# A change to a kernel

A Trainium2 kernel in raw Bass. Each change is traced through the code before it is run; then its result is given, and at the end why.

## The inputs

From the reference program:

~~~python
kernel_name = 'mk_lm_tower_d2_tok_ids1024_r4_63945b'
~~~

The reference program's inputs, by name, type and shape:

~~~text
x: int32 [16, 128]
L0_tok_domain_map: int32 [50257]
L0_tok_emb_table: float32 [50257, 256]
L0_tok_W_exp: float32 [8, 32, 256]
L0_tok_W_proj: float32 [8, 256, 32]
L0_attn_W_dq: float32 [128, 256]
L0_attn_W_uq: float32 [256, 128]
L0_attn_W_dkv: float32 [128, 256]
L0_attn_W_uk: float32 [256, 128]
L0_attn_W_uv: float32 [256, 128]
L0_attn_W_o: float32 [256, 256]
L0_ffn_gate_w: float32 [256, 8]
L0_ffn_gate_b: float32 [8]
L0_ffn_expert_w: float32 [8, 256, 256]
L0_ffn_expert_b: float32 [8, 256]
L1_attn_conv_w: float32 [256, 4]
L1_attn_in_w: float32 [64, 256]
L1_attn_in_b: float32 [64]
L1_attn_dt_w: float32 [16, 256]
L1_attn_dt_b: float32 [16]
L1_attn_tr_w: float32 [64, 16]
L1_attn_out_w: float32 [256, 64]
L1_attn_out_b: float32 [256]
L1_ffn_w_gate: float32 [704, 256]
L1_ffn_w_up: float32 [704, 256]
L1_ffn_w_down: float32 [256, 704]
~~~

## The kernel

This version passes the check below. Parts that the changes do not touch are left out, as marked.

~~~python
import concourse.bass as bass
from concourse import mybir
from contextlib import ExitStack
F32 = mybir.dt.float32
BF16 = mybir.dt.bfloat16
I32 = mybir.dt.int32
ALU = mybir.AluOpType
ACT = mybir.ActivationFunctionType
AX = mybir.AxisListType
SEQS = 16
T = 128
D = 256
KD = D // 128
DOMAINS = 8
EXPAND = 32
LATENT = 128
HEADS = 16
HS = D // HEADS
GROUP = 32
QUARTERS = 4
HPQ = HEADS // QUARTERS
EXPERTS = 8
EPQ = EXPERTS // QUARTERS
STATE = 64
RANK = 16
TAPS = 4
INNER = 704
KI = 6
BLOCK = 16
LN_EPS = 1e-5
THRESHOLD = 0.1
MASKED = -1e30
PAIRS = SEQS // 2
EXPONENT_BITS = 0x7F800000
HALF_BIT = 0x00400000
MAGIC = float(2 ** 22)
GU_TILES = 2 * INNER // 128
FIRST_PIECE = 24
FIRST_COPY = 116
DRIVE_STEPS = 16
TIE_DOWN = 1.0 + 2.0 ** -22
def tower(nc, ids, domain_map, emb_table, w_expand, w_project, w_dq, w_uqT, w_dq_rows, w_dkv,
# ... lines 43 to 45 left out
    with ctx:
        def sb(name, shape, dt=F32):
            return ctx.enter_context(nc.sbuf_tensor(name, shape, dt))
        def sem(name):
            return ctx.enter_context(nc.semaphore(name))
        def sems(name, count):
            return [sem(f"{name}{k}") for k in range(count)]
# ... lines 53 to 58 left out
        ident = sb("ident", [128, 128])
# ... lines 60 to 64 left out
        wexp_sb = sb("wexp_sb", [128, KD, D])
        wproj_sb = sb("wproj_sb", [128, KD, D])
# ... lines 67 to 100 left out
        xT = sb("xT", [128, 2, KD, T])
        e_tok = sb("e_tok", [T, 2, D])
        eT = sb("eT", [128, 2, KD, T])
# ... lines 104 to 108 left out
        v_aug = sb("v_aug", [T, 2, HEADS, HS + 1])
        neg_max = sb("neg_max", [T, 2, HEADS])
        probs = sb("probs", [T, 2, HEADS, T])
        probsT = sb("probsT", [T, 2, HEADS, T])
# ... lines 113 to 115 left out
        n2T = sb("n2T", [128, 2, KD, T])
# ... lines 117 to 145 left out
        psum = ctx.enter_context(nc.psum_tensor("psum", [128, 8, 512], F32))
        pq = psum[:, 0:4, :]
        pback = [psum[:, 4 + u, :] for u in (0, 1)]
        pfront = [psum[:, 6 + u, :] for u in (0, 1)]
# ... lines 150 to 167 left out
        baseT_done, xT_ready = sem("baseT_done"), sem("xT_ready")
        expand_done, masked = sem("expand_done"), sem("masked")
        maskT_done, eT_ready = sem("maskT_done"), sem("eT_ready")
        proj_done, h1_done = sem("proj_done"), sem("h1_done")
# ... lines 172 to 177 left out
        v_done, v_ready = sem("v_done"), sem("v_ready")
        s_done, s_max, p_ready = sems("s_done", 4), sems("s_max", 4), sems("p_ready", 4)
        pt_done, pt_ready = sems("pt_done", 4), sems("pt_ready", 4)
        y_done, y_rsum, y_scaled, h2_done = sem("y_done"), sem("y_rsum"), sem("y_scaled"), sem("h2_done")
        xn2T_done, n2T_ready = sem("xn2T_done"), sem("n2T_ready")
# ... lines 183 to 191 left out
        delta_done, d_stored = sem("delta_done"), sem("d_stored")
# ... lines 193 to 202 left out
        block = ctx.enter_context(nc.Block())
        def head_of(g, j):
            return HPQ * QUARTERS // 2 * (j // 2) + 2 * g + j % 2
        def wait(eng, s, value):
            if isinstance(value, int) and value <= 0:
                return
            eng.wait_ge(s, value)
        def wait_apart(eng, s, value):
            if not isinstance(value, int):
                eng.wait_ge(s, 1)
            eng.wait_ge(s, value)
        def counts(eng, i):
            if isinstance(i, int):
                return 2 * i, [2 * i + 1, 2 * i + 2]
            return eng.snap(2 * i), [eng.snap(2 * i + 1), eng.snap(2 * i + 2)]
        def count(eng, i, u, ahead=0):
            return 2 * i + u + ahead + 1 if isinstance(i, int) else eng.snap(2 * i + (u + ahead + 1))
        def over_steps(eng, step):
            step(0, 0, 4)
            step(0, 1, 4)
            with eng.Fori(1, PAIRS - 2) as i:
                step(i, 0, 4)
                step(i, 1, 4)
            step(PAIRS - 2, 0, 3)
            step(PAIRS - 2, 1, 2)
            step(PAIRS - 1, 0, 1)
            step(PAIRS - 1, 1, 0)
        def flat_of(tensor):
            return tensor[:] if len(tensor.shape) == 2 else tensor[:].rearrange("p k n -> p (k n)")
        def later(eng, n, by):
            return n + by if isinstance(n, int) else eng.snap(n + by)
        def seq(tensor, i, u):
            if isinstance(i, int):
                return tensor[:, 2 * i + u, :]
            return tensor[:, bass.ds(2 * i + u, 1), :].rearrange("p s d -> p (s d)")
        def over_pairs(eng, body):
            body(-1, front=True, back=False)
            body(0, front=True, back=True)
            with eng.Fori(1, PAIRS - 1) as i:
                body(i, front=True, back=True)
            body(PAIRS - 1, front=False, back=True)
# ... lines 244 to 267 left out
        ATTENTION_LOADS = 10
# ... lines 269 to 293 left out
        def _(pool):
            def gather(pair):
                for b in (2 * pair, 2 * pair + 1):
                    for dst, table in ((hidden[:, b, :], emb_table), (dom_i[:, b:b + 1], domain_map)):
                        pool.indirect_dma_start(
                            out=dst, out_offset=None, in_=table,
                            in_offset=bass.IndirectOffsetOnAxis(ap=ids_sb[:, b:b + 1], axis=0)
                        ).then_inc(gathered[min(pair, 2)], 16)
            pool.wait_ge(ids_loaded, 16)
            gather(0)
            pool.memset(ident[:], 1.0).then_inc(pool_set, 1)
            pool.memset(ident_bf[:], 1.0).then_inc(pool_set, 1)
            pool.memset(causal_bf[:], 0.0).then_inc(pool_set, 1)
# ... lines 307 to 315 left out
            pool.affine_select(out=causal_bf[:], in_=causal_bf[:], compare_op=ALU.is_ge, fill=MASKED,
                               base=0, pattern=[[0, HPQ], [-1, 128]], channel_multiplier=1).then_inc(masks_set, 1)
            def rstd_of(k, u, n):
                pool.wait_ge(ln_aggr[k], n)
                pool.tensor_tensor(rstd[:, k, u, :], meanvar[:, k, u, 1:2], ln_eps_col[:],
                                   ALU.add).then_inc(ln_eps[k], 1)
                pool.wait_ge(ln_eps[k], n)
                pool.tensor_tensor(rstd[:, k, u, :], rstd[:, k, u, :], minus_half[:],
                                   ALU.pow).then_inc(ln_rstd[k], 1)
            def body(i, front, back):
# ... lines 326 to 328 left out
                if front:
                    if isinstance(i, int):
                        pool.wait_ge(gathered[i + 1], 64)
                    for u in (0, 1):
                        wait(pool, baseT_done, fbefore)
                        pool.tensor_copy(x_tok[:, u, :], seq(hidden, i + 1, u)).then_inc(base_copied, 1)
                if not back:
# ... lines 336 to 377 left out
            def states(i, u, n):
                wait(pool, outp_done, later(pool, n, -2))
                g, p = ((x[:, :, 2 * i + u] if isinstance(i, int)
                         else x[:, :, bass.ds(2 * i + u, 1)].rearrange("p t s -> p (t s)"))
                        for x in (gated_all, proj_all))
                pool.tensor_tensor(stT[0:STATE, u, :], g, p, ALU.add).then_inc(st_ready, 1)
            def rescale(values, scales, dst, given, n):
                v3, d3 = (x.rearrange("p (b e) -> p b e", e=BLOCK) for x in (values, dst))
                pool.tensor_tensor(d3, v3, scales.unsqueeze(2).to_broadcast(list(v3.shape)),
                                   ALU.mult).then_inc(given, 1)
            def x_rescaled(u, n):
                pool.wait_ge(qx[8], n)
                wait(pool, xqT_done, later(pool, n, -2))
                rescale(xa[:, u, :], xsc[:, u, 1, :], xq[:, u, :], qx[9], n)
            def h_rescaled(u, n):
                pool.wait_ge(qh[8], n)
                wait(pool, hqT_done[1], later(pool, n, -2))
                rescale(hm[:, u, :], hsc[:, u, 1, :], hq[:, u, :], qh[9], n)
            pool.wait_ge(silu_done, T)
# ... lines 397 to 405 left out
            def step(i, u, left):
                if left >= 3:
                    rstd_of(3, 1 - u, count(pool, i, u, 3))
                if left >= 4:
                    states(i + 2, u, count(pool, i, u, 4))
                if left >= 2:
                    x_rescaled(u, count(pool, i, u, 2))
                h_rescaled(u, count(pool, i, u))
            over_steps(pool, step)
        @block.tensor
        def _(pe):
            mm = nc.tensor.matmul
            pe.wait_ge(a_weights, 16 * ATTENTION_LOADS)
            for k in range(KD):
                last = mm(pfront[0][:, 0:LATENT], wuq_sb[:, k, :], wuk_sb[:, k, :],
                          start=(k == 0), stop=(k == KD - 1))
            last.then_inc(prep_pe, 1)
            for k in range(KD):
                last = mm(pback[0][:, 0:D], wuv_sb[:, k, :], woT_sb[:, k, :],
                          start=(k == 0), stop=(k == KD - 1))
            last.then_inc(prep_pe, 1)
            pe.wait_ge(prep_copied, 1)
            mm(pfront[1][:, 0:D], uk_prod[:], wdqr_sb[:], start=True, stop=True).then_inc(prep_pe, 1)
            pe.wait_ge(masks_set, 3)
            def transposes(bank, src, rows=T, chunks=KD):
                for k in range(chunks):
                    last = nc.tensor.transpose(bank[:, k * 128:k * 128 + rows], src[:, k * 128:(k + 1) * 128],
                                               ident[:])
                return last
            def body(i, front, back):
                before, n = counts(pe, i) if back else (None, None)
                fbefore, fn = counts(pe, i + 1) if front else (None, None)
                def scores(u):
                    for g in range(QUARTERS):
                        if u == 0:
                            wait(pe, moe_read[g], before)
                        else:
                            pe.wait_ge(p_ready[g], n[0])
                        if g == 0:
                            pe.wait_ge(q_ready, n[u])
                            pe.wait_ge(k_ready, n[u])
                        for j in range(HPQ):
                            last = mm(pq[:, g, j * T:(j + 1) * T], qT[g * GROUP:(g + 1) * GROUP, u, j // 2, :],
                                      kT[g * GROUP:(g + 1) * GROUP, u, j % 2, j // 2, :], start=(j == 0),
                                      stop=False, skip_group_check=True)
                        last = mm(pq[:, g, :], ident_bf[:], causal_bf[:].rearrange("p h q -> p (h q)"),
                                  start=False, stop=True, skip_group_check=True)
                        last.then_inc(s_done[g], 1)
                def attend(u):
                    def transpose_quarter(g):
                        pe.wait_ge(p_ready[g], n[u])
                        if u == 0:
                            pe.wait_ge(p_ready[g], n[1])
                        else:
                            pe.wait_ge(pt_ready[g], n[0])
                        for j in range(HPQ):
                            last = nc.tensor.transpose(pq[:, g, j * T:(j + 1) * T], probs[:, u, HPQ * g + j, :],
                                                       ident[:])
                        last.then_inc(pt_done[g], 1)
                    def values_quarter(g):
                        pe.wait_ge(pt_ready[g], n[u])
                        if g == 0:
                            pe.wait_ge(v_ready, n[u])
                            wait(pe, d_stored, before)
                        for j in range(HPQ):
                            h = head_of(g, j)
                            last = mm(pback[u][:, h * (HS + 1):(h + 1) * (HS + 1)], probsT[:, u, HPQ * g + j, :],
                                      v_aug[:, u, h, :], start=True, stop=True)
                        return last
                    transpose_quarter(0)
                    transpose_quarter(1)
                    for g in range(QUARTERS):
                        if g + 2 < QUARTERS:
                            transpose_quarter(g + 2)
                        last = values_quarter(g)
                    last.then_inc(y_done, 1)
                def gate_input(u):
                    if isinstance(i, int) and 2 * i + u == 0:
                        pe.wait_ge(a_rest, 16 * (len(a_loads) - ATTENTION_LOADS))
                    pe.wait_ge(ln_norm[1], n[u])
                    transposes(pback[u], n2_tok[:, u, :]).then_inc(xn2T_done, 1)
                def gate(u):
                    pe.wait_ge(n2T_ready, n[u])
                    mm(pback[u][:, 0:EXPERTS], ones_row[:], gateb_sb[:], start=True, stop=False)
                    for k in range(KD):
                        last = mm(pback[u][:, 0:EXPERTS], n2T[:, u, k, :], gatew_sb[:, k, :],
                                  start=False, stop=(k == KD - 1))
                    last.then_inc(gate_done, 1)
                def experts(u, g):
                    if u == 0:
                        pe.wait_ge(pt_ready[g], n[1])
                    else:
                        pe.wait_ge(moe_read[g], n[0])
                    for k in range(KD):
                        last = mm(pq[:, g, :], n2T[:, u, k, :],
                                  expw_sb[:, k, EPQ * g:EPQ * (g + 1), :].rearrange("p e n -> p (e n)"),
                                  start=(k == 0), stop=(k == KD - 1))
                    last.then_inc(moe_done[g], 1)
                def gate_transposed(u):
                    pe.wait_ge(w_ready, n[u])
                    nc.tensor.transpose(pback[u][0:EXPERTS, 0:T], g_w[:, u, :], ident[:]).then_inc(wT_done, 1)
                def expert_bias(u):
                    pe.wait_ge(wT_ready, n[u])
                    mm(pback[u][:, 0:D], wT[:, u, :], expb_sb[:], start=True, stop=True).then_inc(bias_done, 1)
                def recurrence_transposed(u):
                    pe.wait_ge(ln_norm[2], n[u])
                    transposes(pback[u], n3_tok[:, u, :]).then_inc(xn3T_done, 1)
                def recurrence_inputs(u):
                    if isinstance(i, int) and 2 * i + u == 0:
                        pe.wait_ge(dve_set, 6)
                    pe.wait_ge(n3T_ready, n[u])
                    now = [(TAPS - 1, k) for k in range(KD)]
                    steps = [now[0]] + [(j, k) for j in range(TAPS - 1) for k in range(KD)] + [now[1]]
                    for x, (j, k) in enumerate(steps):
                        m = STATE + RANK if j == TAPS - 1 else STATE
                        last = mm(pback[u][0:m, 0:T], intap[:, j, k, 0:m], n3T[:, u, k, j:j + T],
                                  start=(x == 0), stop=(x == len(steps) - 1), skip_group_check=True)
                    last.then_inc(in_done, 1)
                def delta(u):
                    pe.wait_ge(dt_ready, n[u])
                    pe.wait_ge(p_stored, n[u])
                    mm(pback[u][0:STATE, 0:T], trw_sb[STATE:, :], dt_act[STATE:, u, :],
                       start=True, stop=True).then_inc(delta_done, 1)
                def heads(u, ready, w, x, done):
                    pe.wait_ge(ready, fn[u])
                    for c in range(KD):
                        last = mm(pfront[u][:, c * T:(c + 1) * T], w[:, c * 128:(c + 1) * 128], x,
                                  start=True, stop=True)
                    last.then_inc(done, 1)
                def values(u):
                    pe.wait_ge(k_ready, fn[u])
                    mm(pfront[u][:, 0:D], latT[:, u, 1, :], veff_sb[:], start=True, stop=True).then_inc(v_done, 1)
                if front:
                    for u in (0, 1):
                        pe.wait_ge(base_copied, fn[u])
                        wait(pe, v_ready, fbefore)
                        transposes(pfront[u], x_tok[:, u, :]).then_inc(baseT_done, 1)
                if back:
                    scores(0)
                if front:
                    for u in (0, 1):
                        pe.wait_ge(xT_ready, fn[u])
                        for k in range(KD):
                            last = mm(pfront[u][:, 0:D], xT[:, u, k, :], wexp_sb[:, k, :],
                                      start=(k == 0), stop=(k == KD - 1))
                        last.then_inc(expand_done, 1)
                if back:
                    scores(1)
                if front:
                    for u in (0, 1):
                        pe.wait_ge(masked, fn[u])
                        transposes(pfront[u], e_tok[:, u, :]).then_inc(maskT_done, 1)
                if back:
                    attend(0)
                if front:
                    for u in (0, 1):
                        pe.wait_ge(eT_ready, fn[u])
                        for k in range(KD):
                            last = mm(pfront[u][:, 0:D], eT[:, u, k, :], wproj_sb[:, k, :],
                                      start=(k == 0), stop=(k == KD - 1))
                        last.then_inc(proj_done, 1)
                if back:
                    attend(1)
                    gate_input(0)
                if front:
                    for u in (0, 1):
                        pe.wait_ge(ln_norm[0], fn[u])
                        transposes(pfront[u], n_tok[:, u, :]).then_inc(xnT_done, 1)
                if back:
                    gate(0)
                    experts(0, 0)
                    experts(0, 1)
                    experts(0, 2)
                    gate_transposed(0)
                    gate_input(1)
                    experts(0, 3)
                    expert_bias(0)
                    gate(1)
                if front:
                    for u in (0, 1):
                        pe.wait_ge(nT_ready, fn[u])
                        for half_no, w in enumerate((wdq_sb, wdkv_sb)):
                            for k in range(KD):
                                last = mm(pfront[u][:, half_no * T:(half_no + 1) * T], w[:, k, :], nT[:, u, k, :],
                                          start=(k == 0), stop=(k == KD - 1))
                        last.then_inc(lat_done, 1)
                if back:
                    experts(1, 0)
                    experts(1, 1)
                    experts(1, 2)
                    gate_transposed(1)
                    recurrence_transposed(0)
                    experts(1, 3)
                    expert_bias(1)
                    recurrence_inputs(0)
# ... lines 601 to 624 left out
            for m in range(GU_TILES):
                bank = job % QUARTERS
                if job >= QUARTERS:
                    pe.wait_ge(wt_copied, job - QUARTERS + 1)
                for k in range(KD):
                    last = nc.tensor.transpose(pq[:, bank, k * 128:(k + 1) * 128],
                                               wgu_raw[:, m, k * 128:(k + 1) * 128], ident[:])
                last.then_inc(wt_pe, 1)
                job += 1
            pe.wait_ge(w_fp4, 2)
            for k in range(KI):
                bank = job % QUARTERS
                pe.wait_ge(wt_copied, job - QUARTERS + 1)
                rows = min(128, INNER - 128 * k)
                for m in range(KD):
                    last = nc.tensor.transpose(pq[0:rows, bank, m * 128:(m + 1) * 128],
                                               wd_raw[:, m, k * 128:k * 128 + rows], ident[:])
                last.then_inc(wt_pe, 1)
                job += 1
            pe.wait_ge(wt_copied, job)
            def outp(u, n):
                pe.wait_ge(st_ready, n)
                if isinstance(n, int) and n <= 3:
                    wait(pe, h4_done, n - 1)
                else:
                    pe.wait_ge(xqT_ready, later(pe, n, -2))
                mm(poutp, stT[:, u, :], outw_sb[:], start=True, stop=True).then_inc(outp_done, 1)
            def x_transposed(u, n, outputs):
                pe.wait_ge(qx[9], n)
                pe.wait_ge(h4_done, outputs)
                transposes(pxT, xq[:, u, :]).then_inc(xqT_done, 1)
            def gate_up(u, n):
                pe.wait_ge(xqT_ready, n)
                for c in range(3):
                    c0, c1 = c * 512, min((c + 1) * 512, 2 * INNER)
                    for k in range(KD):
                        last = mm(pgu[u][:, c0:c1], xqT[:, u, k, :], wguT[:, k, c0:c1],
                                  start=(k == 0), stop=(k == KD - 1))
                last.then_inc(gu_done, 1)
            def down(u, n, between):
# ... lines 665 to 672 left out
                between()
                wait(pe, res_ready, later(pe, n, -1))
                for k in range(KI):
                    rows = min(128, INNER - 128 * k)
# ... lines 677 to 688 left out
            def step(i, u, left):
                if left >= 1:
                    gate_up(1 - u, count(pe, i, u, 1))
                if left >= 2:
                    x_transposed(u, count(pe, i, u, 2), SEQS if left == 2 else count(pe, i, u, 3))
                down(u, count(pe, i, u), lambda: outp(u, count(pe, i, u, 4)) if left >= 4 else None)
            over_steps(pe, step)
        @block.scalar
        def _(act):
            def copy(dst, src, s, **kw):
                nc.scalar.activation(dst, src, ACT.Copy, **kw).then_inc(s, 1)
            act.wait_ge(prep_pe, 1)
            copy(uk_prod[:], pfront[0][:, 0:LATENT], prep_copied)
            act.wait_ge(prep_pe, 2)
            copy(veff_sb[:], pback[0][:, 0:D], prep_copied)
            act.wait_ge(prep_pe, 3)
            copy(keff_sb[:], pfront[1][:, 0:D], prep_copied)
            act.wait_ge(parity_step, 2)
            def body(i, front, back):
                before, n = counts(act, i) if back else (None, None)
                fbefore, fn = counts(act, i + 1) if front else (None, None)
                def exps(u):
                    for g in range(QUARTERS):
                        act.wait_ge(s_max[g], n[u])
                        if g == 0:
                            wait(act, pt_done[3], before)
                        for j in range(HPQ):
                            h = HPQ * g + j
                            last = nc.scalar.activation(probs[:, u, h, :], pq[:, g, j * T:(j + 1) * T], ACT.Exp,
                                                        bias=neg_max[:, u, h:h + 1])
                        last.then_inc(p_ready[g], 1)
                def probs_out(u, g):
                    act.wait_ge(pt_done[g], n[u])
                    copy(probsT[:, u, HPQ * g:HPQ * (g + 1), :].rearrange("p h q -> p (h q)"),
                         pq[:, g, :], pt_ready[g])
                def gate_input(u):
                    act.wait_ge(xn2T_done, n[u])
                    copy(n2T[:, u].rearrange("p k t -> p (k t)"), pback[u][:, 0:D], n2T_ready)
                def gate(u):
                    act.wait_ge(gate_max, n[u])
                    nc.scalar.activation(g_exp[:, u, :], pback[u][:, 0:EXPERTS], ACT.Exp,
                                         bias=g_small[:, u, 0:1], accum_out=g_small[:, u, 1:2]).then_inc(gate_exp, 1)
                def gate_transposed(u):
                    act.wait_ge(wT_done, n[u])
                    copy(wT[:, u, :], pback[u][0:EXPERTS, 0:T], wT_ready)
                def recurrence_transposed(u):
                    act.wait_ge(xn3T_done, n[u])
                    copy(n3T[:, u, :, TAPS - 1:], pback[u][:, 0:D].rearrange("p (k t) -> p k t", k=KD), n3T_ready)
                def recurrence_inputs(u):
                    act.wait_ge(in_done, n[u])
                    nc.scalar.activation(dt_act[STATE:, u, :], pback[u][STATE:STATE + RANK, 0:T], ACT.Tanh,
                                         bias=dtb_sb[STATE:, :]).then_inc(dt_ready, 1)
                def queries(u):
                    act.wait_ge(q_done, fn[u])
                    copy(qT[:, u].rearrange("p g t -> p (g t)"), pfront[u][:, 0:D], q_ready, scale=HS ** -0.5)
                def keys(u):
                    act.wait_ge(k_done, fn[u])
                    for r in (0, 1):
                        last = nc.scalar.activation(kT[:, u, r].rearrange("p g t -> p (g t)"), pfront[u][:, 0:D],
                                                    ACT.Identity, scale=of_parity[:, r:r + 1])
                    last.then_inc(k_ready, 1)
                if front:
                    for u in (0, 1):
                        act.wait_ge(baseT_done, fn[u])
                        copy(xT[:, u].rearrange("p k t -> p (k t)"), pfront[u][:, 0:D], xT_ready)
                if back:
                    exps(0)
                    exps(1)
                if front:
                    for u in (0, 1):
                        act.wait_ge(maskT_done, fn[u])
                        copy(eT[:, u].rearrange("p k t -> p (k t)"), pfront[u][:, 0:D], eT_ready)
                if back:
                    probs_out(0, 3)
                    for g in range(QUARTERS):
                        probs_out(1, g)
                    gate_input(0)
                if front:
                    for u in (0, 1):
                        act.wait_ge(xnT_done, fn[u])
                        copy(nT[:, u].rearrange("p k t -> p (k t)"), pfront[u][:, 0:D], nT_ready)
                if back:
                    gate(0)
                    gate_transposed(0)
                    gate_input(1)
                    gate(1)
                if front:
                    for u in (0, 1):
                        act.wait_ge(lat_done, fn[u])
                        copy(latT[:, u].rearrange("p k t -> p (k t)"), pfront[u][:, 0:D], lat_ready)
                if back:
                    gate_transposed(1)
                    recurrence_transposed(0)
                    recurrence_inputs(0)
                if front:
                    queries(0)
                    queries(1)
                    keys(0)
                if back:
                    recurrence_transposed(1)
# ... lines 789 to 796 left out
            def x_transposed(u, n):
                act.wait_ge(xqT_done, n)
                copy(xqT[:, u].rearrange("p k t -> p (k t)"), pxT, xqT_ready)
            def silu(u, n):
                act.wait_ge(gu_done, n)
                wait(act, hm_ready, later(act, n, -2))
                nc.scalar.activation(sil[:, u, :], pgu[u][:, 0:INNER], ACT.Silu).then_inc(sil_gate, 1)
            def h_transposed(u, n):
                act.wait_ge(hqT_done[0], n)
                copy(hqT[:, u, 0:4, :].rearrange("p k t -> p (k t)"), pgu[u][:, 0:512], hqT_ready[0])
                act.wait_ge(hqT_done[1], n)
                rows = INNER - 128 * (KI - 1)
                nc.scalar.activation(hqT[:, u, KI - 2, :], pgu[u][:, 512:640], ACT.Copy)
                copy(hqT[0:rows, u, KI - 1, :], pgu[u][0:rows, 640:768], hqT_ready[1])
            x_transposed(0, 1)
            silu(0, 1)
            x_transposed(1, 2)
            def step(i, u, left):
                if left >= 1:
                    silu(1 - u, count(act, i, u, 1))
                if left >= 2:
                    x_transposed(u, count(act, i, u, 2))
                h_transposed(u, count(act, i, u))
            over_steps(act, step)
        @block.vector
        def _(dve):
            V = nc.vector
            def fp4(k, src, tmp, mag, sc, steps, n):
                s3, t3 = (x.rearrange("p (b e) -> p b e", e=BLOCK) for x in (src, tmp))
                def per_block(c):
                    return sc[:, c, :].unsqueeze(2).to_broadcast([s3.shape[0], s3.shape[1], BLOCK])
                if k > 0:
                    dve.wait_ge(steps[k - 1], n)
                if k == 0:
                    V.tensor_reduce(sc[:, 0, :], s3, AX.X, ALU.max, apply_absolute_value=True).then_inc(steps[0], 1)
                elif k == 1:
                    V.tensor_scalar(sc[:, 1, :], sc[:, 0, :], 1.0 / 6.0, 1e-12, ALU.mult,
# ... lines 834 to 847 left out
                elif k == 8:
                    V.tensor_tensor(tmp, tmp, mag, ALU.subtract).then_inc(steps[8], 1)
            V.memset(v_aug[:], 1.0).then_inc(dve_set, 1)
            V.memset(n3T[:], 0.0).then_inc(dve_set, 1)
            V.memset(stT[:], 1.0).then_inc(dve_set, 1)
# ... lines 853 to 861 left out
            def taps():
                dve.wait_ge(a_rest, 16 * (len(a_loads) - ATTENTION_LOADS))
                for j in range(TAPS):
                    for k in range(KD):
                        if j == TAPS - 1:
                            last = V.scalar_tensor_tensor(out=intap[:, j, k, 0:STATE], in0=inw_sb[:, k, :],
                                                          scalar=convw_sb[:, k, j:j + 1], in1=inw_sb[:, k, :],
                                                          op0=ALU.mult, op1=ALU.add)
                        else:
                            last = V.tensor_scalar(intap[:, j, k, 0:STATE], inw_sb[:, k, :],
                                                   convw_sb[:, k, j:j + 1], None, ALU.mult)
                last.then_inc(dve_set, 1)
            def route(part):
                a, b = ((0, 2), (2, 4), (4, SEQS))[part]
                dve.wait_ge(gathered[part], 32 * (b - a))
                if part == 0:
                    dve.wait_ge(pool_set, 5 + DOMAINS)
                V.tensor_copy(dom_f[:, a:b], dom_i[:, a:b]).then_inc(route_step, 1)
                dve.wait_ge(route_step, 2 * part + 1)
                V.tensor_tensor(routed[:, a:b, :], dom_f[:, a:b].unsqueeze(2).to_broadcast([T, b - a, DOMAINS]),
                                dom_no[:].unsqueeze(1).to_broadcast([T, b - a, DOMAINS]),
                                ALU.is_equal).then_inc(route_step, 1)
                dve.wait_ge(route_step, 2 * part + 2)
            def ln_stats_of(k, u, n, x, ready):
                wait_apart(dve, ready, n)
                V.bn_stats(stats[:, k, u, :], x).then_inc(ln_stats[k], 1)
            def ln_aggregate(k, u, n):
                wait_apart(dve, ln_stats[k], n)
                V.bn_aggr(meanvar[:, k, u, :], stats[:, k, u, :]).then_inc(ln_aggr[k], 1)
            def ln_stat(k, u, n, x, ready):
                ln_stats_of(k, u, n, x, ready)
                ln_aggregate(k, u, n)
            def ln_apply(k, u, n, x, dst):
                dve.wait_ge(ln_rstd[k], n)
                V.tensor_scalar(dst, x, meanvar[:, k, u, 0:1], rstd[:, k, u, :], ALU.subtract,
                                ALU.mult).then_inc(ln_norm[k], 1)
            def weight_scales():
                dve.wait_ge(b_weights, 16 * len(b_loads))
                raws = ((wgu_raw, wgu_sc), (wd_raw, wd_sc))
                for raw, sc in raws:
                    V.tensor_reduce(sc[:, 0, :], raw[:].rearrange("p k (b e) -> p (k b) e", e=BLOCK), AX.X,
                                    ALU.max, apply_absolute_value=True).then_inc(w_scales, 1)
                dve.wait_ge(w_scales, 2)
                for raw, sc in raws:
# ... lines 906 to 912 left out
            def body(i, front, back):
                before, n = counts(dve, i) if back else (None, None)
                fbefore, fn = counts(dve, i + 1) if front else (None, None)
                def maxima(u):
                    for g in range(QUARTERS):
                        dve.wait_ge(s_done[g], n[u])
                        V.tensor_reduce(neg_max[:, u, HPQ * g:HPQ * (g + 1)],
                                        pq[:, g, :].rearrange("p (h k) -> p h k", h=HPQ), AX.X, ALU.max,
                                        negate=True).then_inc(s_max[g], 1)
                def probs_out(u, g):
                    dve.wait_ge(pt_done[g], n[u])
                    V.tensor_copy(probsT[:, u, HPQ * g:HPQ * (g + 1), :].rearrange("p h q -> p (h q)"),
                                  pq[:, g, :]).then_inc(pt_ready[g], 1)
                def attention_out(u):
                    yv = pback[u][:, 0:HEADS * (HS + 1)].rearrange("p (h d) -> p h d", h=HEADS)
                    dve.wait_ge(y_done, n[u])
                    V.reciprocal(rsum[:, u, :], yv[:, :, HS]).then_inc(y_rsum, 1)
                    dve.wait_ge(y_rsum, n[u])
                    V.tensor_tensor(y_tok[:, u, :].rearrange("p (h d) -> p h d", h=HEADS), yv[:, :, 0:HS],
                                    rsum[:, u, :].unsqueeze(2).to_broadcast([T, HEADS, HS]),
                                    ALU.mult).then_inc(y_scaled, 1)
                    dve.wait_ge(y_scaled, n[u])
                    V.tensor_tensor(seq(hidden, i, u), seq(hidden, i, u), y_tok[:, u, :], ALU.add).then_inc(h2_done, 1)
                    ln_stat(1, u, n[u], seq(hidden, i, u), h2_done)
                def gate(u):
                    dve.wait_ge(gate_done, n[u])
                    V.tensor_reduce(g_small[:, u, 0:1], pback[u][:, 0:EXPERTS], AX.X, ALU.max,
                                    negate=True).then_inc(gate_max, 1)
                def gate_weights(u):
                    dve.wait_ge(gate_exp, n[u])
# ... lines 943 to 959 left out
                def mix(u):
                    chains = (acc, acc2)
                    dve.wait_ge(w_ready, n[u])
                    for g in range(QUARTERS):
                        dve.wait_ge(moe_done[g], n[u])
                        if g:
                            dve.wait_ge(moe_read[g - 1], n[u])
                        for x in range(EPQ):
                            a, e = chains[x], EPQ * g + x
                            p = pq[:, g, x * D:(x + 1) * D]
                            if g == 0:
                                last = V.tensor_scalar(a[:, u, :], p, g_w[:, u, e:e + 1], None, ALU.mult)
                            else:
                                last = V.scalar_tensor_tensor(out=a[:, u, :], in0=p, scalar=g_w[:, u, e:e + 1],
                                                              in1=a[:, u, :], op0=ALU.mult, op1=ALU.add)
                        last.then_inc(moe_read[g], 1)
                    dve.wait_ge(moe_read[QUARTERS - 1], n[u])
                    V.tensor_tensor(acc[:, u, :], acc[:, u, :], acc2[:, u, :], ALU.add).then_inc(mix_step[0], 1)
                    dve.wait_ge(bias_done, n[u])
                    dve.wait_ge(mix_step[0], n[u])
                    V.tensor_tensor(acc[:, u, :], pback[u][:, 0:D], acc[:, u, :], ALU.add).then_inc(mix_step[1], 1)
                    dve.wait_ge(mix_step[1], n[u])
                    V.tensor_tensor(seq(hidden, i, u), seq(hidden, i, u), acc[:, u, :], ALU.add).then_inc(h3_done, 1)
                    ln_stat(2, u, n[u], seq(hidden, i, u), h3_done)
                def step_major(tensor, u):
                    if isinstance(i, int):
                        return tensor[:, 0:T, 2 * i + u]
                    return tensor[:, 0:T, bass.ds(2 * i + u, 1)].rearrange("p t s -> p (t s)")
                def projected(u):
                    dve.wait_ge(in_done, n[u])
                    V.tensor_scalar(step_major(proj_all, u), pback[u][0:STATE, 0:T], inb_sb[:], None,
                                    ALU.add).then_inc(p_stored, 1)
                def deltas(u):
                    dve.wait_ge(delta_done, n[u])
                    V.tensor_scalar(step_major(delta_all, u), pback[u][0:STATE, 0:T], 1.0, None, ALU.mult).then_inc(d_stored, 1)
                def values(u):
                    dve.wait_ge(v_done, fn[u])
                    V.tensor_copy(v_aug[:, u, :, 0:HS],
                                  pfront[u][:, 0:D].rearrange("p (h d) -> p h d", h=HEADS)).then_inc(v_ready, 1)
                if front and isinstance(i, int) and i < 1:
                    route(i + 1)
                if back:
                    maxima(0)
                if front:
                    for u in (0, 1):
                        dve.wait_ge(expand_done, fn[u])
                        V.tensor_tensor(e_tok[:, u, :].rearrange("p (n e) -> p n e", n=DOMAINS),
                                        pfront[u][:, 0:D].rearrange("p (n e) -> p n e", n=DOMAINS),
                                        seq(routed, i + 1, u).unsqueeze(2).to_broadcast([T, DOMAINS, EXPAND]),
                                        ALU.mult).then_inc(masked, 1)
                if back:
                    maxima(1)
                    for g in range(3):
                        probs_out(0, g)
                    attention_out(0)
                if front:
                    for u in (0, 1):
                        dve.wait_ge(proj_done, fn[u])
                        V.scalar_tensor_tensor(out=seq(hidden, i + 1, u), in0=pfront[u][:, 0:D], scalar=0.1,
                                               in1=seq(hidden, i + 1, u), op0=ALU.mult, op1=ALU.add).then_inc(h1_done, 1)
                        ln_stat(0, u, fn[u], seq(hidden, i + 1, u), h1_done)
                if back:
                    ln_apply(1, 0, n[0], seq(hidden, i, 0), n2_tok[:, 0, :])
                if front:
                    for u in (0, 1):
                        ln_apply(0, u, fn[u], seq(hidden, i + 1, u), n_tok[:, u, :])
                if back:
                    attention_out(1)
                    gate(0)
                    gate_weights(0)
                    ln_apply(1, 1, n[1], seq(hidden, i, 1), n2_tok[:, 1, :])
                    mix(0)
                    gate(1)
                    gate_weights(1)
                    ln_apply(2, 0, n[0], seq(hidden, i, 0), n3_tok[:, 0, :])
                    mix(1)
                    projected(0)
                    ln_apply(2, 1, n[1], seq(hidden, i, 1), n3_tok[:, 1, :])
# ... lines 1038 to 1051 left out
            over_pairs(dve, body)
            dve.wait_ge(d_stored, SEQS)
            dve.wait_ge(p_stored, SEQS)
            V.tensor_copy(u_now[:], delta_all[:, 0, :]).then_inc(u_ready, 1)
            def drive_piece(p):
                a, b = p * DRIVE_STEPS, (p + 1) * DRIVE_STEPS
                V.tensor_tensor(drive[:, a:b, :], proj_all[:, a:b, :], delta_all[:, a + 1:b + 1, :],
                                ALU.add).then_inc(drive_ready, 1)
            def weight_copy(job):
                bank = job % QUARTERS
                dve.wait_ge(wt_pe, job + 1)
                if job < GU_TILES:
                    V.tensor_copy(wguT[:, :, job * 128:(job + 1) * 128],
                                  pq[:, bank, 0:D].rearrange("p (k n) -> p k n", k=KD)).then_inc(wt_copied, 1)
                else:
                    k = job - GU_TILES
                    rows = min(128, INNER - 128 * k)
                    V.tensor_copy(wdT[0:rows, k, :], pq[0:rows, bank, 0:D]).then_inc(wt_copied, 1)
            drive_piece(0)
            pieces = [(wgu_tmp[:, m, :], wgu_mag[:, m, :]) for m in range(GU_TILES)]
            pieces += [(x, y) for x, y in ((wd_tmp[:, c:min(c + D, KD * INNER)], wd_mag[:, c:min(c + D, KD * INNER)])
                                           for c in range(0, KD * INNER, D))]
            for t in range(T):
# ... lines 1075 to 1083 left out
                if 0 <= part < len(pieces):
                    tmp, mag = pieces[part]
                    if not odd:
                        dve.wait_ge(w_scaled, 1 if part < GU_TILES else 2)
                        V.tensor_scalar(mag.bitcast(I32), tmp.bitcast(I32), EXPONENT_BITS, HALF_BIT,
                                        ALU.bitwise_and, ALU.bitwise_or).then_inc(w_bits, 1)
                    else:
                        dve.wait_ge(w_bits, part + 1)
                        V.tensor_scalar(mag, mag, 1.5, MAGIC, ALU.max, ALU.mult).then_inc(w_magic, 1)
            for job in range(GU_TILES, GU_TILES + KI):
                weight_copy(job)
            def add_outp(i, u, n):
                dve.wait_ge(outp_done, n)
                V.tensor_tensor(seq(hidden, i, u), poutp, seq(hidden, i, u), ALU.add).then_inc(h4_done, 1)
            def x_norm(i, u, n):
                wait(dve, qx[9], later(dve, n, -2))
                ln_apply(3, u, n, seq(hidden, i, u), xa[:, u, :])
            def x_fp4(k, u, n):
                if k == 0:
                    dve.wait_ge(ln_norm[3], n)
                fp4(k, xa[:, u, :], xa[:, u, :], xmag[:, u, :], xsc[:, u], qx, n)
            def h_product(u, n):
                dve.wait_ge(sil_gate, n)
                wait(dve, qh[9], later(dve, n, -2))
                V.tensor_tensor(hm[:, u, :], sil[:, u, :], pgu[u][:, INNER:2 * INNER],
                                ALU.mult).then_inc(hm_ready, 1)
            def h_fp4(k, u, n):
                if k == 0:
                    dve.wait_ge(hm_ready, n)
                fp4(k, hm[:, u, :], hm[:, u, :], hmag[:, u, :], hsc[:, u], qh, n)
            def result(i, u, n, stores_before):
                dve.wait_ge(down_done, n)
                wait(dve, stored[u], stores_before)
                V.tensor_tensor(res[:, u, :], pdown, seq(hidden, i, u), ALU.add).then_inc(res_ready, 1)
            def x_stats(i, u, n):
                add_outp(i, u, n)
                ln_stats_of(3, u, n, seq(hidden, i, u), h4_done)
                ln_aggregate(3, u, n)
# ... lines 1122 to 1157 left out
def kernel(**inputs):
# ... lines 1159 to 1195 left out
    for name, a in laid.items():
        a = np.ascontiguousarray(a)
        arrays[f"in_{name}"] = a
        args.append(nc.dram_tensor(f"in_{name}", a.shape, mybir.dt.from_np(a.dtype), kind="ExternalInput").ap())
    args.append(nc.dram_tensor("result", (SEQS, T, D), F32, kind="ExternalOutput").ap())
# ... lines 1201 to 1204 left out
~~~

## The check

Each version is built for the chip and then run in the instruction-level simulator with its race detector on. The run must end, and the outputs must be finite and agree with the reference within bounds. A version can fail by a data race, a semaphore race, a deadlock, NaN or inf, wrong values, a read of memory that it has not written, or a refusal by the build. The simulator fills memory that was never written with NaN and refuses most reads of bytes that still belong to an earlier tile.

## Change 1, to the kernel above

~~~diff
--- before.py
+++ after.py
@@ -451,34 +451,27 @@
                         last = mm(pq[:, g, :], ident_bf[:], causal_bf[:].rearrange("p h q -> p (h q)"),
                                   start=False, stop=True, skip_group_check=True)
                         last.then_inc(s_done[g], 1)
-                def attend(u):
-                    def transpose_quarter(g):
-                        pe.wait_ge(p_ready[g], n[u])
-                        if u == 0:
-                            pe.wait_ge(p_ready[g], n[1])
-                        else:
-                            pe.wait_ge(pt_ready[g], n[0])
-                        for j in range(HPQ):
-                            last = nc.tensor.transpose(pq[:, g, j * T:(j + 1) * T], probs[:, u, HPQ * g + j, :],
-                                                       ident[:])
-                        last.then_inc(pt_done[g], 1)
-                    def values_quarter(g):
-                        pe.wait_ge(pt_ready[g], n[u])
-                        if g == 0:
-                            pe.wait_ge(v_ready, n[u])
-                            wait(pe, d_stored, before)
-                        for j in range(HPQ):
-                            h = head_of(g, j)
-                            last = mm(pback[u][:, h * (HS + 1):(h + 1) * (HS + 1)], probsT[:, u, HPQ * g + j, :],
-                                      v_aug[:, u, h, :], start=True, stop=True)
-                        return last
-                    transpose_quarter(0)
-                    transpose_quarter(1)
-                    for g in range(QUARTERS):
-                        if g + 2 < QUARTERS:
-                            transpose_quarter(g + 2)
-                        last = values_quarter(g)
-                    last.then_inc(y_done, 1)
+                def probs_transposed(u, g):
+                    pe.wait_ge(p_ready[g], n[u])
+                    if u == 0:
+                        pe.wait_ge(p_ready[g], n[1])
+                    else:
+                        pe.wait_ge(pt_ready[g], n[0])
+                    for j in range(HPQ):
+                        last = nc.tensor.transpose(pq[:, g, j * T:(j + 1) * T], probs[:, u, HPQ * g + j, :],
+                                                   ident[:])
+                    last.then_inc(pt_done[g], 1)
+                def attend(u, g):
+                    pe.wait_ge(pt_ready[g], n[u])
+                    if g == 0:
+                        pe.wait_ge(v_ready, n[u])
+                        wait(pe, d_stored, before)
+                    for j in range(HPQ):
+                        h = head_of(g, j)
+                        last = mm(pback[u][:, h * (HS + 1):(h + 1) * (HS + 1)], probsT[:, u, HPQ * g + j, :],
+                                  v_aug[:, u, h, :], start=True, stop=True)
+                    if g == QUARTERS - 1:
+                        last.then_inc(y_done, 1)
                 def gate_input(u):
                     if isinstance(i, int) and 2 * i + u == 0:
                         pe.wait_ge(a_rest, 16 * (len(a_loads) - ATTENTION_LOADS))
@@ -492,6 +485,8 @@
                                   start=False, stop=(k == KD - 1))
                     last.then_inc(gate_done, 1)
                 def experts(u, g):
+                    if g == 0:
+                        pe.wait_ge(n2T_ready, n[u])
                     if u == 0:
                         pe.wait_ge(pt_ready[g], n[1])
                     else:
@@ -540,40 +535,66 @@
                         pe.wait_ge(base_copied, fn[u])
                         wait(pe, v_ready, fbefore)
                         transposes(pfront[u], x_tok[:, u, :]).then_inc(baseT_done, 1)
+                def expand(u):
+                    pe.wait_ge(xT_ready, fn[u])
+                    for k in range(KD):
+                        last = mm(pfront[u][:, 0:D], xT[:, u, k, :], wexp_sb[:, k, :],
+                                  start=(k == 0), stop=(k == KD - 1))
+                    last.then_inc(expand_done, 1)
+                def masked_transposed(u):
+                    pe.wait_ge(masked, fn[u])
+                    transposes(pfront[u], e_tok[:, u, :]).then_inc(maskT_done, 1)
+                def project(u):
+                    pe.wait_ge(eT_ready, fn[u])
+                    for k in range(KD):
+                        last = mm(pfront[u][:, 0:D], eT[:, u, k, :], wproj_sb[:, k, :],
+                                  start=(k == 0), stop=(k == KD - 1))
+                    last.then_inc(proj_done, 1)
                 if back:
                     scores(0)
-                if front:
-                    for u in (0, 1):
-                        pe.wait_ge(xT_ready, fn[u])
-                        for k in range(KD):
-                            last = mm(pfront[u][:, 0:D], xT[:, u, k, :], wexp_sb[:, k, :],
-                                      start=(k == 0), stop=(k == KD - 1))
-                        last.then_inc(expand_done, 1)
-                if back:
                     scores(1)
-                if front:
-                    for u in (0, 1):
-                        pe.wait_ge(masked, fn[u])
-                        transposes(pfront[u], e_tok[:, u, :]).then_inc(maskT_done, 1)
-                if back:
-                    attend(0)
-                if front:
-                    for u in (0, 1):
-                        pe.wait_ge(eT_ready, fn[u])
-                        for k in range(KD):
-                            last = mm(pfront[u][:, 0:D], eT[:, u, k, :], wproj_sb[:, k, :],
-                                      start=(k == 0), stop=(k == KD - 1))
-                        last.then_inc(proj_done, 1)
-                if back:
-                    attend(1)
+                    probs_transposed(0, 0)
+                    probs_transposed(0, 1)
+                    probs_transposed(0, 2)
+                if front:
+                    expand(0)
+                if back:
+                    probs_transposed(0, 3)
+                    attend(0, 0)
+                    probs_transposed(1, 0)
+                if front:
+                    expand(1)
+                if back:
+                    attend(0, 1)
+                    probs_transposed(1, 1)
+                if front:
+                    masked_transposed(0)
+                if back:
+                    attend(0, 2)
+                    probs_transposed(1, 2)
+                if front:
+                    masked_transposed(1)
+                if back:
+                    attend(0, 3)
+                    probs_transposed(1, 3)
+                if front:
+                    project(0)
+                if back:
+                    attend(1, 0)
+                    attend(1, 1)
+                if front:
+                    project(1)
+                if back:
+                    attend(1, 2)
+                    attend(1, 3)
                     gate_input(0)
+                    experts(0, 0)
                 if front:
                     for u in (0, 1):
                         pe.wait_ge(ln_norm[0], fn[u])
                         transposes(pfront[u], n_tok[:, u, :]).then_inc(xnT_done, 1)
                 if back:
                     gate(0)
-                    experts(0, 0)
                     experts(0, 1)
                     experts(0, 2)
                     gate_transposed(0)
@@ -754,14 +775,21 @@
                 if back:
                     exps(0)
                     exps(1)
-                if front:
-                    for u in (0, 1):
-                        act.wait_ge(maskT_done, fn[u])
-                        copy(eT[:, u].rearrange("p k t -> p (k t)"), pfront[u][:, 0:D], eT_ready)
+                def masked_transposed(u):
+                    act.wait_ge(maskT_done, fn[u])
+                    copy(eT[:, u].rearrange("p k t -> p (k t)"), pfront[u][:, 0:D], eT_ready)
                 if back:
                     probs_out(0, 3)
-                    for g in range(QUARTERS):
-                        probs_out(1, g)
+                    probs_out(1, 0)
+                    probs_out(1, 1)
+                if front:
+                    masked_transposed(0)
+                if back:
+                    probs_out(1, 2)
+                if front:
+                    masked_transposed(1)
+                if back:
+                    probs_out(1, 3)
                     gate_input(0)
                 if front:
                     for u in (0, 1):
@@ -1000,6 +1028,10 @@
                     route(i + 1)
                 if back:
                     maxima(0)
+                if back:
+                    maxima(1)
+                    for g in range(3):
+                        probs_out(0, g)
                 if front:
                     for u in (0, 1):
                         dve.wait_ge(expand_done, fn[u])
@@ -1008,9 +1040,6 @@
                                         seq(routed, i + 1, u).unsqueeze(2).to_broadcast([T, DOMAINS, EXPAND]),
                                         ALU.mult).then_inc(masked, 1)
                 if back:
-                    maxima(1)
-                    for g in range(3):
-                        probs_out(0, g)
                     attention_out(0)
                 if front:
                     for u in (0, 1):
~~~

### Trace

1. The hunks, in order.
 - PE hunk 1: `attend(u)` is split into `probs_transposed(u, g)` (banks `pq[g]`, `probs`, `p_ready`, `pt_ready`, `pt_done`) and `attend(u, g)` (`pback[u]`, `probsT`, `v_aug`, `pt_ready`, `v_ready`, `d_stored`, `y_done`).
 - PE hunk 2: `experts(u, g)` gains a wait on `n2T_ready` at g = 0.
 - PE hunk 3: `expand`, `masked_transposed` and `project` (`pfront[u]`) are woven among the attention quarters. `scores(1)` comes before them, and `experts(0, 0)` moves ahead of the `n_tok` transposes and `gate(0)`.
 - ACT hunk: the two `eT` copies are placed between `probs_out(1, 1)`, `probs_out(1, 2)` and `probs_out(1, 3)`.
 - DVE hunks: `maxima(1)` and `probs_out(0, 0..2)` move before the two `masked` products.

2. Names and the front-only trip i = -1. Each new helper is defined in the same `body` before its first call. With `back` false, PE runs base transposes 0, 1, `expand(0)`, `expand(1)`, `masked_transposed(0)`, `(1)`, `project(0)`, `(1)`. With fn = [1, 2], ACT makes `xT_ready` 1, 2, then waits for `maskT_done` 1, 2. DVE waits for `expand_done` 1, 2 and gives `masked` 1, 2, then waits for `proj_done` 1, 2. No wait points at a later instruction of its own producer, so this trip completes.

3. Can the score phase now block, since PE does `scores(1)` before any `expand`? Trip i = 0: n = [1, 2], fn = [3, 4]. PE `scores(0)` gives `s_done[g]` 1; DVE `maxima(0)` gives `s_max[g]` 1; ACT, after its `xT` copies (`baseT_done` 3, 4 come earlier on PE), runs `exps(0)`, giving `p_ready[g]` 1. PE `scores(1)` gives `s_done[g]` 2. DVE reaches `maxima(1)` directly, because it no longer has to pass `dve.wait_ge(expand_done, fn[u])`. That move is necessary: `expand` now follows `scores(1)` and three transposed quarters. ACT gives `p_ready[g]` 2. The chain closes.

4. Transposed quarters and the woven front work, i = 0. PE `probs_transposed(0, 0..2)` needs `p_ready` 1 and 2, both given. DVE `probs_out(0, 0..2)` gives `pt_ready[0..2]` 1. PE `expand(0)` needs `xT_ready` 3. `probs_transposed(0, 3)` feeds ACT's `probs_out(0, 3)`, its first item after `exps(1)`, so `pt_ready[3]` is 1. PE `attend(0, 0)` and `probs_transposed(1, 0)` need `pt_ready[0]` 1. Then `expand(1)` gives `expand_done` 4. DVE, after its three copies, makes `masked` 3 and 4 before `attention_out(0)`.

5. Does ACT's mixed order agree with PE's? ACT waits in the order `pt_done[0]` 2, `pt_done[1]` 2, `maskT_done` 3, `pt_done[2]` 2, `maskT_done` 4, `pt_done[3]` 2. PE issues `probs_transposed(1, 0)`, `(1, 1)`, `masked_transposed(0)`, `probs_transposed(1, 2)`, `masked_transposed(1)`, `probs_transposed(1, 3)`. The two sequences match. PE's waits in between include `masked` 3, 4 and `pt_ready[1..3]` 1, all supplied in step 4. `project(0)` needs `eT_ready` 3 and `attend(1, g)` needs `pt_ready[g]` 2, both from ACT items already enabled.

6. Could DVE stall against the later part? `attention_out(0)` needs `y_done` 1, from `attend(0, 3)`. It then needs `proj_done` 3 and 4, and `project(1)` precedes `gate_input(0)`, which waits for `ln_norm[1]` 1. DVE supplies this by `ln_apply(1, 0, ...)` after the projections. Pool's order of `rstd_of` is partly left out, but DVE's order of `ln_aggr` increments (norm 1 u 0, norm 0 u 0, norm 0 u 1, norm 1 u 1) is unaltered. `attention_out(1)` needs `y_done` 2, which follows without a wait on DVE's later work.

7. `experts(0, 0)` moved ahead: does it read `n2T` too early or overwrite a live bank? ACT `gate_input(0)` copies `pback[0]` to `n2T[:, 0]` and increments `n2T_ready`; the added `pe.wait_ge(n2T_ready, n[u])` covers the read. Bank `pq[0]` was last read by `probs_out(1, 0)`, and `pe.wait_ge(pt_ready[g], n[1])` covers that. For pair 0, `expw_sb` sits behind the `a_rest` wait in `gate_input(0)`, still earlier on PE. The early `moe_done[0]` is consumed by `mix(0)` after `w_ready`. For u = 1 the new wait repeats the one in `gate(1)`. ACT reaches `gate_input(0)` after `probs_out(1, 3)`, which needs nothing beyond this point.

8. Banks 0 to 3. `scores(1)` overwrites `pq[g]` after `p_ready[g]` n[0], which follows both the DVE maximum and the ACT exponentials. `probs_transposed(0, g)` waits for n[1], so `maxima(1)` and `exps(1)` have left the bank. `probs_transposed(1, g)` waits for the copy of u 0. `scores(0)` of the next pair waits for `moe_read[g]` of 2i. Every change of engine in a bank has a semaphore, so the bank collision that the Trainium skill's PSUM page warns of has no opening here.

9. Banks 4 to 7. `attend(0, g)` fills disjoint columns of bank 4 with one `start=True, stop=True` matmul per head. A start clears only bits, not data, and no group stays open across the others. `y_done` sits on the last matmul of `attend(u, 3)`; the Trainium skill's TensorE page states that matmuls complete in program order, so it covers quarters 0 to 2. DVE may read bank 4 while PE writes bank 5 in `attend(1, ...)`. `gate_input(0)` overwrites bank 4 after `ln_norm[1]`, which follows DVE's reads. In banks 6 and 7 the chain `xT_ready`, `masked`, `eT_ready`, `ln_norm[0]` stands before each overwrite.

10. Is `d_stored` still enough for `attend`? It is waited for only at g = 0, with 2i. For u = 0 this comes before any write to bank 4 in the pair, and for u = 1 `attend(1, 0)` repeats it. The `probs_transposed` calls issued before it touch only `pq`. The DVE tail of `body` is partly left out, but no `deltas` call lies in the moved region.

11. SBUF reuse across trips, middle i = 3: before 6, n [7, 8], fn [9, 10]. `exps` waits for `pt_done[3]` 6, from `probs_transposed(1, 3)`, still the last transpose of `probs` in a pair, so quarters 0 to 2 and u 0 are covered too. `probsT[:, u]` is rewritten only after `pt_done[g]` of this pair, which PE issues after last pair's `attend`. `neg_max[:, 1]` is rewritten after `s_done` 8, behind `moe_read` 6 and hence behind the old exponentials. `e_tok` is rewritten after `expand_done` 9/10 and `eT` after `maskT_done` 9/10, both after the old PE reads. `v_aug` for the next pair follows `v_done`, after all `attend` calls.

12. Can two increments meet one wait? `pt_ready[0..2]` is raised by DVE for u 0 and ACT for u 1. The second needs `pt_done[g]` n[1], whose transpose waited for `pt_ready[g]` n[0], so 7 always precedes 8. Sharing of `n2T_ready`, `maskT_done` and `y_done` does not arise: each has one producing engine. Last trip i = 7: `front` is false, n = [15, 16], and the back items alone keep the same PE and ACT order.

13. Weighing: no cycle and no uncovered access emerges. The riskiest new access is the read of `n2T` with the overwrite of `pq[0]` in `experts(0, 0)`, closed by `pe.wait_ge(n2T_ready, n[u])` and `pe.wait_ge(pt_ready[g], n[1])`. The riskiest order is ACT's interleaving, closed by step 5. The arithmetic is the same, so the forecast is a pass.

Verdict before the run: it passes the check (chance of passing: 91 in 100).

### Result

The version passed the check.

## Why change 1 passed

A near version failed with a data race:

~~~text
RaceCondition: Single-core race (core 0)
WRITE(n2T) without proper synchronization with prior op READ(n2T) which is PE instruction #166, but this WRITE is only synchronized with PE instructions through #165.
Prior Instruction I-740 :  PE Matmult wait:S[pt_ready0]>=2 out=[dt.float32@psum_set:[[4096, 128], [1, 512]]] in=[dt.float32@expw_sb_set:[[4096, 128], [1, 512]], dt.float32@n2T_set:[[512, 128], [1, 128]]] start_tensor_calc=True stop_tensor_calc=False tile_size=(128, 128) tile_position=(0, 0) 
[cut]
~~~

From that version to this one:

~~~diff
--- before.py
+++ after.py
@@ -486,4 +486,6 @@
                     last.then_inc(gate_done, 1)
                 def experts(u, g):
+                    if g == 0:
+                        pe.wait_ge(n2T_ready, n[u])
                     if u == 0:
                         pe.wait_ge(pt_ready[g], n[1])
~~~

The place most easily broken is the early `experts(0, 0)`. It now follows `gate_input(0)` directly, ahead of `gate(0)`. In the passing kernel `gate(0)` came first on PE, and its `pe.wait_ge(n2T_ready, n[u])` ordered the ACT copy into `n2T` before both its own reads and those of the experts.

The move takes `experts(0, 0)` out from behind that wait. Its other wait, `pt_ready[0]` at n[1], covers only bank `pq[0]`. ACT writes `n2T` in its own `gate_input(u)` after `act.wait_ge(xn2T_done, n[u])`, and PE raises `xn2T_done` on the transposes issued just before the expert matmuls. So the copy is ordered after those transposes but not against the matmuls.

The near version lacked only the two added lines in `experts`. Its message says exactly this: the WRITE of `n2T` is synchronized with PE through #165, while the READ is #166, a matmul with `wait:S[pt_ready0]>=2` and operands `expw_sb` and `n2T`. The wait value 2 is n[1] of pair 0.

With `if g == 0: pe.wait_ge(n2T_ready, n[u])` the read follows the copy; the next copy follows later PE transposes through `xn2T_done`. The rule, from code and message: a read by another engine needs a wait that covers its producer's write.

On a chip. No chip run of this version is shown, and a pass in the simulator leaves that open.

The trace in hindsight. The forecast was right. Step 7 decided it: it asked whether the moved `experts(0, 0)` reads `n2T` too early, and closed that with the added wait on `n2T_ready`, the line whose absence made the near version fail. Step 13 named the same access as the riskiest. Steps 3 to 5 rightly tie the DVE and ACT reordering to the new PE order, and the passing run agrees that no cycle exists in the simulator. Steps 6 and 10 touch left-out parts of `body` and say so; the unseen Pool order of `rstd_of` is no longer an open doubt for this run.

To carry over. When a consumer is moved ahead of a sibling on the same in-order engine, list the waits that sibling made on its behalf. A wait that frees the output bank need not cover the input operand.
